# A change to a kernel

A Trainium2 kernel in Tile for eight cores. Each change is traced through the code before it is run; then its result is given, and at the end why.

## The inputs

From the reference program:

~~~python
kernel_name = 'mk_sandwich_d1_jaxref_r8_35c113'
~~~

The reference program's inputs, by name, type and shape, before any split over the cores:

~~~text
L0_attn_x: bfloat16 [2, 1024, 128]
L0_attn_Wq: bfloat16 [128, 128]
L0_attn_bq: bfloat16 [128]
L0_attn_Wk: bfloat16 [128, 128]
L0_attn_bk: bfloat16 [128]
L0_attn_Wv: bfloat16 [128, 128]
L0_attn_bv: bfloat16 [128]
L0_attn_Wo: bfloat16 [128, 128]
L0_attn_bo: bfloat16 [128]
L0_ffn_Wqkv: bfloat16 [6, 128, 3072]
L0_ffn_q_scale: bfloat16 [6, 64]
L0_ffn_k_scale: bfloat16 [6, 64]
L0_ffn_Wo: bfloat16 [6, 1024, 128]
L0_ffn_ln_g: bfloat16 [6, 128]
L0_ffn_ln_b: bfloat16 [6, 128]
L0_ffn_W1: bfloat16 [6, 128, 682]
L0_ffn_b1: bfloat16 [6, 682]
L0_ffn_W2: bfloat16 [6, 341, 128]
L0_ffn_b2: bfloat16 [6, 128]
~~~

## The kernel

This version passes the check below. Parts that the changes do not touch are left out, as marked.

~~~python
import numpy as np
import ml_dtypes
import concourse.bass as bass
import concourse.tile as tile
from concourse import mybir
BF = mybir.dt.bfloat16
F32 = mybir.dt.float32
I32 = mybir.dt.int32
A = mybir.AluOpType
AF = mybir.ActivationFunctionType
X = mybir.AxisListType.X
G = [list(range(8))]
DEPTH = 6
# ... lines 14 to 16 left out
def _consts():
# ... lines 18 to 21 left out
    ms0 = ms.copy()
# ... lines 23 to 28 left out
    mt0 = mt.copy()
    mt0[:32, :32] = NEG
    core = np.zeros((8, 128, 129), np.float32)
    for c in range(8):
        first = c % 4 == 0
        core[c, :, :64] = ms0 if first else ms
        core[c, :, 64:128] = mt0 if first else mt
        core[c, :, 128] = 0.0 if first else 1.0
    p = np.arange(128)
    com = {}
    com["ident"] = np.eye(128)
    com["center"] = np.eye(128) - 1.0 / 128
    com["mean"] = np.full((128, 128), 1.0 / 128)
    com["ms"] = ms
    com["mt"] = mt
    com["two"] = (p[:, None] // 64 == np.arange(2)[None, :]) * 1.0
    com["eye"] = (p[:, None] % 32 == np.arange(32)[None, :]) * 1.0
    for b in range(2):
        com[f"blk{b}"] = ((p[:, None] // 64 == p[None, :] // 64) & (p[:, None] // 32 % 2 == b)) * 1.0
    com["bd"] = (p[:, None] // 8 == np.arange(16)[None, :]) * 1.0
    offs, cols, o = {}, [], 0
    for k, v in com.items():
        offs[k] = (o, v.shape[1])
        o += v.shape[1]
        cols.append(v)
    if o % 2:
        cols.append(np.zeros((128, 1)))
# ... lines 56 to 59 left out
    fr = t[:, None] * inv[None]
    base = (half + 0.4 * 64) / (1.4 * 64)
    sc = base[None] ** ((t[:, None] - 512) / 16.0)
    cos, sin = np.cos(fr), np.sin(fr)
    cc = np.concatenate
    cos, sin = 256 * cos, 256 * sin
    rot = np.stack([
        8 * cc([cos * sc, cos * sc], 1), 8 * cc([sin * sc, -sin * sc], 1),
# ... lines 68 to 73 stand in the diff
    out = outs[0]
    core_np, com_np, OFF, rot_np = _consts()
    core_d = nc.inline_tensor(core_np, "c_core")
    com_d = nc.inline_tensor(com_np, "c_com")
    rot_d = nc.inline_tensor(rot_np, "c_rot")
    import contextlib
    st = contextlib.ExitStack()
    with st:
        cp = st.enter_context(tc.sbuf_pool(name="const", bufs=1))
        wp = st.enter_context(tc.sbuf_pool(name="work", bufs=2))
# ... lines 84 to 104 stand in the diff
        nc.scalar.dma_start(out=com[:], in_=com_d[:, :])
        c_ = {k: com[:, o:o + n] for k, (o, n) in OFF.items()}
        wr = cp.tile([128, 4, 128], BF, name="wr")
        for n, nm in enumerate(["Wq", "Wk", "Wv", "Wo"]):
            nc.sync.dma_start(out=wr[:, n, :], in_=ins["L0_attn_" + nm][:, :])
        bq = cp.tile([128, 1], BF, name="bq")
        nc.scalar.dma_start(out=bq[:], in_=ins["L0_attn_bq"][:].rearrange("(p o) -> p o", o=1))
        brow = cp.tile([1, 3, 128], BF, name="brow")
        for n, nm in enumerate(["bk", "bv", "bo"]):
            nc.scalar.dma_start(out=brow[:, n, :], in_=ins["L0_attn_" + nm][:].rearrange("(o d) -> o d", o=1))
        pid_s = nc.sync.partition_id()
        core = cp.tile([128, 129], BF, name="core")
        nc.sync.dma_start(out=core[:], in_=core_d[bass.ds(pid_s, 1), :, :].rearrange("o p f -> p (o f)"))
        rot = cp.tile([128, 2, 4, 64], F32, name="rot")
        nc.sync.dma_start(out=rot[:], in_=rot_d[bass.ds(pid_s, 1), :, :].rearrange("o (n p) (f d) -> p (o n) f d", p=128, f=4))
        qs = cp.tile([128, 2, DEPTH, 64], BF, name="qs")
        nc.scalar.dma_start(out=qs[:, 0], in_=ins["L0_ffn_q_scale"][:, :].rearrange("(o l) d -> o l d", o=1).to_broadcast([128, DEPTH, 64]))
        nc.scalar.dma_start(out=qs[:, 1], in_=ins["L0_ffn_k_scale"][:, :].rearrange("(o l) d -> o l d", o=1).to_broadcast([128, DEPTH, 64]))
        wqkv, wo, w1, w2 = [], [], [], []
        b1 = cp.tile([128, DEPTH, 2, 384], BF, name="b1")
        lng = cp.tile([128, DEPTH], BF, name="lng")
        lnb = cp.tile([128, DEPTH], BF, name="lnb")
        b2 = cp.tile([128, DEPTH], BF, name="b2")
        v.memset(b1[:], 0.0)
        for l in range(DEPTH):
            a = wqp.tile([128, 3072], BF, name="wqkv")
            b = cp.tile([128, 8, 128], BF, name=f"wo{l}")
# ... lines 132 to 135 left out
            wqkv.append(a); wo.append(b); w1.append(c); w2.append(d)
        for l in range(DEPTH):
            nc.sync.dma_start(out=wqkv[l][:], in_=ins["L0_ffn_Wqkv"][l])
            if l == 0:
                for nm, t in (("ln_g", lng), ("ln_b", lnb), ("b2", b2)):
                    nc.sync.dma_start(out=t[:], in_=ins["L0_ffn_" + nm][:, :].rearrange("l d -> d l"), allow_slow_non_contiguous=True)
                nc.sync.dma_start(out=b1[0:1, :, :, :341], in_=ins["L0_ffn_b1"][:, :].rearrange("(o l) (h f) -> o l h f", o=1, h=2))
            nc.sync.dma_start(out=wo[l][:], in_=ins["L0_ffn_Wo"][l].rearrange("(c p) d -> p c d", p=128))
            nc.sync.dma_start(out=w1[l][:, :, :341], in_=ins["L0_ffn_W1"][l].rearrange("p (h f) -> p h f", h=2))
            nc.sync.dma_start(out=w2[l][:, 0:2, :], in_=ins["L0_ffn_W2"][l, 0:256].rearrange("(c p) d -> p c d", p=128))
            nc.sync.dma_start(out=w2[l][:85, 2, :], in_=ins["L0_ffn_W2"][l, 256:341])
        identf = cp.tile([128, 128], F32, name="identf")
        v.tensor_copy(identf[:], c_["ident"])
        ones = cp.tile([128, 128], BF, name="ones")
        v.memset(ones[:], 1.0)
        eps5 = cp.tile([128, 1], F32, name="eps5")
        v.memset(eps5[:], 1e-5)
        flag = cp.tile([128, 1], F32, name="flag")
        v.tensor_copy(flag[:], core[:, 128:129])
        bqf = cp.tile([128, 1], F32, name="bqf")
        v.tensor_copy(bqf[:], bq[:])
        lngf = cp.tile([128, DEPTH], F32, name="lngf")
        lnbf = cp.tile([128, DEPTH], F32, name="lnbf")
        b2f = cp.tile([128, DEPTH], F32, name="b2f")
        for a, b in ((lngf, lng), (lnbf, lnb), (b2f, b2)):
            g.tensor_copy(a[:], b[:])
        tab = cp.tile([128, 2, 4, DEPTH, 64], BF, name="tab")
# ... lines 163 to 168 left out
        evx = cp.tile([128, 9, 1], BF, name="evx")
        evk = cp.tile([128, 9, 256], BF, name="evk")
        evh = cp.tile([128, 9, 33], BF, name="evh")
        for t in (evx, evk, evh):
            g.memset(t[:, 0, :], 0.0)
        vss = [[cp.tile([128, 16, 65], BF, name=f"vs{a}{b}") for b in range(2)] for a in range(2)]
        vts = [[cp.tile([128, 16, 65], BF, name=f"v{a}{b}") for b in range(2)] for a in range(2)]
# ... lines 176 to 178 left out
        pid_v = v.partition_id()
        def exchange(ev, src, p0, p1):
            with tc.collective(replica_groups=G, shared_outs=[ev[p0:p1, 1:9]], sems=1) as cc:
                inc = cc.remote_dma_broadcast_einops(ev[p0:p1, 1:9], src, remote_sem=cc.sems[0], repeat="R p f -> S p R f")
                cc.wait_inc(cc.sems[0], inc, acquire=[ev[p0:p1, 1:9]])
# ... lines 184 to 203 left out
        xn = wp.tile([128, 2, 128], BF, name="xn")
# ... lines 205 to 226 left out
        v.tensor_tensor(kvm[:], kvp[:, 0:128].rearrange("p (h e) -> p e h", h=16), c_["bd"][:, None, :].to_broadcast([128, 8, 16]), A.mult)
        kvs = wp.tile([128, 9], F32, name="kvs")
        v.tensor_reduce(kvs[:, 0:8], kvm[:], X, A.add)
        v.tensor_copy(kvs[:, 8:9], kvp[:, 128:129])
        evs = cp.tile([128, 8, 9], F32, name="evs")
        with tc.collective(replica_groups=G, shared_outs=[evs[:]], sems=1) as cc:
            inc = cc.remote_dma_broadcast_einops(evs[:], kvs[:], remote_sem=cc.sems[0], repeat="R p f -> S p R f")
            cc.wait_inc(cc.sems[0], inc, acquire=[evs[:]])
        qp = small("qp")
        te.matmul(qp[:, 0:256], wt[:, 0, :], xnT[:], start=True, stop=True)
# ... lines 237 to 239 left out
        s.activation(e[:], qp[:, 0:256], AF.Exp, bias=bqf[:])
        v.tensor_scalar(r[:], qp[:, 0:256], bqf[:], 0.0, A.add, A.max)
        v.scalar_tensor_tensor(phq[:], e[:], 1.0, r[:], A.min, A.add)
# ... lines 243 to 245 left out
        v.tensor_reduce(pick[:], evs[:].rearrange("p (b r) f -> p b f r", b=2), X, A.add)
        v.tensor_copy(kvt[:], pick[:, bass.ds(pid_v // 4, 1), :].rearrange("p o f -> p (o f)"))
        kbd = wp.tile([128, 16, 8], BF, name="kbd")
        v.tensor_tensor(kbd[:], kvt[:, None, 0:8].to_broadcast([128, 16, 8]), c_["bd"][:, :, None].to_broadcast([128, 16, 8]), A.mult)
        zbd = wp.tile([128, 16], BF, name="zbd")
        v.tensor_scalar(zbd[:], c_["bd"], kvt[:, 8:9], None, A.mult)
        x1 = cp.tile([128, 2, 128], F32, name="x1")
        lat = wp.tile([128, 2, 128], F32, name="lat")
        aos = [bank("ao"), bank("ao")]
        lob = wp.tile([128, 2, 128], BF, name="lob")
        for n in range(2):
            lo = small("lo")
            te.matmul(lo[:, 0:128], phq[:, n * 128:(n + 1) * 128], kbd[:].rearrange("p a b -> p (a b)"), start=True, stop=True)
            te.matmul(lo[:, 128:144], phq[:, n * 128:(n + 1) * 128], zbd[:], start=True, stop=True)
            nr = wp.tile([128, 16], F32, name="nr")
            v.tensor_scalar(nr[:], lo[:, 128:144], 1e-6, None, A.add)
            v.reciprocal(nr[:], nr[:])
            v.tensor_tensor(lob[:, n, :].rearrange("p (h e) -> p h e", h=16), lo[:, 0:128].rearrange("p (h e) -> p h e", h=16), nr[:, :, None].to_broadcast([128, 16, 8]), A.mult)
            pt = small("pt", BF)
            te.transpose(pt[:, 0:128], lob[:, n, :], c_["ident"])
            lot = wp.tile([128, 128], BF, name="lot")
            v.tensor_copy(lot[:], pt[:, 0:128])
            te.matmul(aos[n][:, 0:128], ones[0:1, :], brow[0:1, 2, :], start=True, stop=False)
            te.matmul(aos[n][:, 0:128], lot[:], wt[:, 3, :], start=False, stop=True)
        ln_tok(lambda n: aos[n][:, 0:128], lambda n: lat[:, n, :], "b")
        v.tensor_tensor(x1[:], lat[:], xin[:], A.add)
        x0 = wp.tile([128, 2, 128], F32, name="x0")
        ln_tok(lambda n: x1[:, n, :], lambda n: x0[:, n, :], "c")
        XF = cp.tile([128, 289], F32, name="XF")
        def lo_(t, n):
            return t[0:64, 32 + n * 128:32 + (n + 1) * 128]
        def up_(t, n):
            return t[64:128, 33 + n * 128:33 + (n + 1) * 128]
# ... lines 279 to 292 stand in the diff
            v.tensor_scalar(xb[64:128, 0:33], evh[64:128, bass.ds(pid_v, 1), :].rearrange("p o f -> p (o f)"), flag[64:128], None, A.mult)
            v.tensor_scalar(xb[0:64, 0:32], evh[0:64, bass.ds(pid_v, 1), 1:33].rearrange("p o f -> p (o f)"), flag[0:64], None, A.mult)
        xb = newx()
        for n in (1, 0):
            pt = small("ptf")
            te.transpose(pt[:, 0:128], x0[:, n, :], identf[:])
            v.tensor_copy(lo_(xb, n), pt[0:64, 0:128])
# ... lines 300 to 496 stand in the diff
            te.transpose(tl[:, 0:64], lo_(XF, n), identf[0:64, 0:64])
            te.transpose(tu[:, 0:64], up_(XF, n), identf[64:128, 64:128])
            v.tensor_copy(fs[:, n, 0:64], tl[:, 0:64])
            v.tensor_copy(fs[:, n, 64:128], tu[:, 0:64])
        fl = wp.tile([128, 2, 128], F32, name="fl")
        ln_tok(lambda n: fs[:, n, :], lambda n: fl[:, n, :], "d")
        ob = wp.tile([128, 256], BF, name="ob")
        v.tensor_tensor(ob[:], fl[:].rearrange("p a b -> p (a b)"), x1[:].rearrange("p a b -> p (a b)"), A.add)
        every = cp.tile([128, 8, 256], BF, name="every")
        with tc.collective(replica_groups=G, shared_outs=[every[:]], sems=1) as cc:
            inc = cc.remote_dma_broadcast_einops(every[:], ob[:], remote_sem=cc.sems[0], repeat="R p f -> S p R f")
            cc.wait_inc(cc.sems[0], inc, acquire=[every[:]])
        ov = out[:, :, :].flatten_outer_dims().rearrange("(r n p) d -> p r n d", r=8, p=128)
        for q in range(4):
            eng = nc.sync if q % 2 == 0 else nc.scalar
            eng.dma_start(out=ov[:, 2 * q:2 * q + 2], in_=every[:, 2 * q:2 * q + 2].rearrange("p r (n d) -> p r n d", n=2))
~~~

## The check

Each version is built for the chip and then run in the instruction-level simulator with its race detector on. The run must end, and the outputs must be finite and agree with the reference within bounds. A version can fail by a data race, a semaphore race, a deadlock, NaN or inf, wrong values, a read of memory that it has not written, or a refusal by the build. The simulator fills memory that was never written with NaN and refuses most reads of bytes that still belong to an earlier tile. Tile gives a tile its slot at its first write; tiles of one tag take their slots in the order in which the code first writes them, while other ready work may be reordered; a deadlock over slots is found when the kernel is built. The race detector takes semaphore waits and drains, with what follows from them, as order. Queue order serves between TensorE's matmuls and transposes, except in the row-tile case below; on another engine it does not order a compute instruction's write after an earlier compute instruction's read, whatever the distance. It also counts as data races, when nothing orders them, two engines on one PSUM bank and 32-partition quadrant, reads included; two matmuls from different row tiles of one tiling mode into one bank and quadrant; and two Pool instructions in which different Q7 cores both read or both write the same 16 partitions, the cores being counted from each operand's start partition. A wait on an engine's compute instruction covers its earlier compute instructions. Most reads of SBUF or PSUM bytes last written under another tensor's name are refused, padding included.

## Change 1, to the kernel above

~~~diff
--- before.py
+++ after.py
@@ -68,6 +68,108 @@
         cc([cos / sc, cos / sc], 1), cc([sin / sc, -sin / sc], 1)], 1)
     rot = rot.reshape(4, 256, 256).astype(np.float32)
     return core.astype(ml_dtypes.bfloat16), com, offs, cc([rot, rot], 0)
+LAT = {"PE": .18, "ACT": .14, "DVE": .13, "POOL": .1, "SP": .1, "NOP": 0.0}
+CLS = {"dq": 2, "tq": 3, "e": 3, "S": 2, "T": 2, "O": 3, "sm": 2, "f": 2, "h": 4}
+class Unit:
+    pass
+class Graph:
+    def __init__(self):
+        self.units, self.wr = [], {}
+    def unit(self, eng, dur, fn, r=(), w=(), alloc=(), free=(), cls=None, slots=0):
+        un = Unit()
+        un.eng, un.dur, un.fn, un.r, un.w, un.alloc, un.free, un.cls, un.slots = eng, dur, fn, list(r), list(w), list(alloc), list(free), cls, slots
+        un.i = len(self.units)
+        self.units.append(un)
+        for k in un.w:
+            self.wr.setdefault(k, []).append(un)
+        return un
+    def schedule(self):
+        for un in self.units:
+            un.deps = [d for k in un.r for d in self.wr[k]]
+            un.succ, un.banks, un.end = [], [], None
+        for un in self.units:
+            un.nd = len(set(d.i for d in un.deps))
+            for d in {d.i: d for d in un.deps}.values():
+                d.succ.append(un)
+        done, topo = [un for un in self.units if un.nd == 0], []
+        cnt = {un.i: un.nd for un in self.units}
+        while done:
+            un = done.pop()
+            topo.append(un)
+            for x in un.succ:
+                cnt[x.i] -= 1
+                if cnt[x.i] == 0:
+                    done.append(x)
+        assert len(topo) == len(self.units)
+        for un in reversed(topo):
+            un.prio = un.dur + LAT[un.eng] + max([x.prio for x in un.succ], default=0.0)
+        engs = ["PE", "ACT", "DVE", "POOL", "SP", "NOP"]
+        free_at = {e: 0.0 for e in engs}
+        ready = {e: [] for e in engs}
+        for un in self.units:
+            un.left, un.rt = un.nd, 0.0
+            if un.left == 0:
+                ready[un.eng].append(un)
+        banks = [(0.0, b) for b in range(8)]
+        held, bank_of, cls_of = {}, {}, {}
+        slot, blk, nblk = 0, 0.0, 256
+        order = []
+        n = 0
+        while n < len(self.units):
+            best = None
+            for e in engs:
+                for un in ready[e]:
+                    t = max(free_at[e], un.rt)
+                    if un.alloc:
+                        m = len(un.alloc)
+                        if held.get(un.cls, 0) + m > CLS[un.cls]:
+                            continue
+                        need = m + (0 if un.cls in ("sm", "e") else 2 - min(1, held.get("sm", 0)) - min(1, held.get("e", 0)))
+                        if len(banks) < need:
+                            continue
+                        t = max(t, sorted(banks)[m - 1][0])
+                    key = (t, -un.prio)
+                    if best is None or key < best[0]:
+                        best = (key, un, t)
+            assert best is not None, "no unit can run"
+            _, un, t = best
+            e = un.eng
+            ready[e].remove(un)
+            dur = un.dur
+            if un.slots:
+                per = dur / un.slots
+                tt = t
+                for _ in range(un.slots):
+                    if slot % nblk == 0:
+                        tt = max(tt, blk + 3.65)
+                        blk = tt
+                    slot += 1
+                    tt += per
+                dur = tt - t
+            un.start, un.end = t, t + dur
+            if e not in ("SP", "NOP"):
+                free_at[e] = un.end
+            if un.alloc:
+                banks.sort()
+                for k in un.alloc:
+                    _, b = banks.pop(0)
+                    bank_of[k], cls_of[k] = b, un.cls
+                    un.banks.append(b)
+                held[un.cls] = held.get(un.cls, 0) + len(un.alloc)
+            for k in un.free:
+                held[cls_of[k]] -= 1
+                banks.append((un.end + LAT[e], bank_of[k]))
+            for x in un.succ:
+                x.left -= 1
+                x.rt = max(x.rt, un.end + LAT[e])
+                if x.left == 0:
+                    ready[x.eng].append(x)
+            order.append(un)
+            n += 1
+        self.span = max(un.end for un in self.units)
+        self.busy = {e: sum(un.end - un.start for un in self.units if un.eng == e) for e in engs}
+        order.sort(key=lambda un: (un.start, un.i))
+        return order
 def kernel(tc, ins, outs):
     nc = tc.nc
     v, s, g, te = nc.vector, nc.scalar, nc.gpsimd, nc.tensor
@@ -84,21 +186,11 @@
         wqp = st.enter_context(tc.sbuf_pool(name="wqp", bufs=6))
         pa = st.enter_context(tc.psum_pool(name="pa", bufs=1))
         st.enter_context(nc.allow_low_precision("bf16 max"))
-        NB = {"dq": 2, "tq": 3, "e": 2, "ss": 1}
-        def bank(name, dt=F32, tag="tq"):
-            return pa.tile([128, 512 if dt == F32 else 1024], dt, name=name, tag=tag, bufs=NB[tag])
+        turn = [0]
+        def bank(name, dt=F32):
+            turn[0] += 1
+            return pa.tile([128, 512 if dt == F32 else 1024], dt, name=name, tag=f"b{turn[0] % 8}", bufs=1)
         small = bank
-        def weave(*gens):
-            gens = list(gens)
-            while gens:
-                for q in list(gens):
-                    try:
-                        next(q)
-                    except StopIteration:
-                        gens.remove(q)
-        def after(inst, prev):
-            if prev is not None:
-                tc.add_manual_dep(inst.ins, prev.ins.name, mybir.DependencyInfo(mybir.DependencyClass.NoSync, mybir.DependencyReason.DATA), reason="order")
         xin = cp.tile([128, 2, 128], BF, name="xin")
         nc.sync.dma_start(out=xin[:], in_=ins["L0_attn_x"][0].rearrange("(n p) d -> p n d", p=128))
         com = cp.tile([128, com_np.shape[1]], BF, name="com")
@@ -279,14 +371,14 @@
         def op_(t, n):
             return t[:, 32 + n * 128:32 + (n + 1) * 128]
         def newx():
-            return wp.tile([128, 289], BF, name="xb", bufs=3)
+            return wp.tile([128, 289], BF, name="xb", bufs=4)
         def send_x(xb):
-            xs = wp.tile([128, 1], BF, name="xsend", bufs=3)
+            xs = wp.tile([128, 1], BF, name="xsend", bufs=2)
             v.tensor_copy(xs[64:128, :], xb[64:128, 288:289])
             exchange(evx, xs[64:128, :], 64, 128)
             v.tensor_scalar(xb[64:128, 32:33], evx[64:128, bass.ds(pid_v, 1), :].rearrange("p o f -> p (o f)"), flag[64:128], None, A.mult)
         def send_halo(xb):
-            xs = wp.tile([128, 33], BF, name="xhalo", bufs=3)
+            xs = wp.tile([128, 33], BF, name="xhalo", bufs=2)
             v.tensor_copy(xs[64:128, :], xb[64:128, 256:289])
             v.tensor_copy(xs[0:64, :], xb[0:64, 255:288])
             exchange(evh, xs[:], 0, 128)
@@ -300,197 +392,326 @@
             v.tensor_copy(up_(xb, n), pt[64:128, 0:128])
             if n == 1:
                 send_halo(xb)
-        last_set = [None]
-        for l in range(DEPTH):
+        G_ = Graph()
+        TT, TS = v.tensor_tensor, v.tensor_scalar
+        wt_ = {}
+        def W_(key, shape, dt, name, bufs):
+            if key not in wt_:
+                wt_[key] = wp.tile(shape, dt, name=name, bufs=bufs)
+            return wt_[key]
+        def psum(b, nm, dt=F32):
+            return pa.tile([128, 512 if dt == F32 else 1024], dt, name=nm, tag=f"b{b}", bufs=1)
+        xbs = {(0, "a"): xb}
+        def X_(l, st):
+            if (l, st) not in xbs:
+                xbs[l, st] = XF if (l, st) == (DEPTH, "a") else newx()
+            return xbs[l, st]
+        pm = {}
+        def layer(l):
             W = wqkv[l]
-            qT = wp.tile([128, 8, 256], BF, name="qT")
-            kT = wp.tile([128, 8, 288], BF, name="kT")
-            vt = vts[l % 2]
-            vsh = vss[l % 2]
-            ys = {}
+            vt, vsh = vts[l % 2], vss[l % 2]
+            QT = lambda: W_(("qT", l), [128, 8, 256], BF, "qT", 2)
+            KT = lambda: W_(("kT", l), [128, 8, 288], BF, "kT", 2)
+            u = G_.unit
             def norms(n, hf):
-                xs = op_(xb, n)
-                sq = wp.tile([128, 8, 128], BF, name=f"sq{n}{hf}")
+                K = (l, n, hf)
                 for i in range(2):
-                    d = bank("dq", tag="dq")
+                    def f(bk, i=i):
+                        d = pm["dq", K, i] = psum(bk[0], "dq")
+                        for c in range(4):
+                            cc = hf * 8 + i * 4 + c
+                            te.matmul(d[:, c * 128:(c + 1) * 128], W[:, cc * 128:(cc + 1) * 128], op_(X_(l, "a"), n), start=True, stop=True)
+                    u("PE", .22, f, r=[("x", l, "a", n), ("xh", l, "a", n)], w=[("dq", K, i)], alloc=[("dq", K, i)], cls="dq", slots=8)
+                    def f(bk, i=i):
+                        sq = W_(("sq", K), [128, 8, 128], BF, f"sq{n}{hf}", 1)
+                        s.activation(sq[:, i * 4:i * 4 + 4].rearrange("p a b -> p (a b)"), pm["dq", K, i][:], AF.Square, scale=256.0)
+                    u("ACT", .48, f, r=[("dq", K, i)], w=[("sq", K)], free=[("dq", K, i)])
+                def f(bk):
+                    ss = pm["ss", K] = psum(bk[0], "ss")
+                    sq = wt_["sq", K]
+                    for c in range(8):
+                        te.matmul(ss[:, 2 * c:2 * c + 2], sq[:, c], c_["two"], start=True, stop=True)
+                u("PE", .35, f, r=[("sq", K)], w=[("ss", K)], alloc=[("ss", K)], cls="sm", slots=16)
+                def f(bk):
+                    y = W_(("y", K), [128, 16], F32, f"y{n}{hf}", 2)
+                    TS(y[:], pm["ss", K][:, 0:16], 1e-24 * 65536.0, None, A.max)
+                u("DVE", .08, f, r=[("ss", K)], w=[("y0", K)], free=[("ss", K)])
+                def f(bk):
+                    s.activation(wt_["y", K][:], wt_["y", K][:], AF.Ln)
+                u("ACT", .11, f, r=[("y0", K), ("LE", l)], w=[("y1", K)])
+                def f(bk):
+                    s.activation(wt_["y", K][:], wt_["y", K][:], AF.Exp, scale=-0.5)
+                u("ACT", .11, f, r=[("y1", K)], w=[("y", K)])
+            def rope(n, hf, k):
+                K = (l, n, hf)
+                R = (l, n, hf, k)
+                i = 2 * hf + k
+                TA, TB = tab[:, n, 2 * hf, l], tab[:, n, 2 * hf + 1, l]
+                def f(bk):
+                    t = pm["tq", R] = psum(bk[0], "tq")
+                    te.matmul(t[:], op_(X_(l, "a"), n), W[:, i * 512:(i + 1) * 512], start=True, stop=True)
+                u("PE", .27, f, r=[("x", l, "a", n), ("xh", l, "a", n)], w=[("tq", R)], alloc=[("tq", R)], cls="tq", slots=2)
+                def f(bk):
+                    qn = W_(("qn", R), [128, 8, 64], BF, "qn", 6)
+                    TT(qn[:], pm["tq", R][:].rearrange("p (h d) -> p h d", h=8), wt_["y", K][:, k * 8:k * 8 + 8, None].to_broadcast([128, 8, 64]), A.mult)
+                u("DVE", .60, f, r=[("tq", R), ("y", K)], w=[("qn", R)], free=[("tq", R)])
+                def f(bk):
+                    uu = W_(("u", R), [128, 8, 64], BF, "u", 6)
+                    TT(uu[:], wt_["qn", R][:], TA[:, None, :].to_broadcast([128, 8, 64]), A.mult)
+                u("DVE", .33, f, r=[("qn", R)], w=[("u", R)])
+                for b in range(2):
+                    def f(bk, b=b):
+                        w = W_(("w", R), [128, 8, 64], BF, "w", 6)
+                        TT(w[:, :, 32 - 32 * b:64 - 32 * b], wt_["qn", R][:, :, 32 * b:32 * b + 32], TB[:, None, 32 * b:32 * b + 32].to_broadcast([128, 8, 32]), A.mult)
+                    u("DVE", .20, f, r=[("qn", R)], w=[("w", R)])
+                def f(bk):
+                    e = pm["e", R] = psum(bk[0], "e")
+                    uf, wf = wt_["u", R][:].rearrange("p h d -> p (h d)"), wt_["w", R][:].rearrange("p h d -> p (h d)")
                     for c in range(4):
-                        cc = hf * 8 + i * 4 + c
-                        te.matmul(d[:, c * 128:(c + 1) * 128], W[:, cc * 128:(cc + 1) * 128], xs, start=True, stop=True)
-                    s.activation(sq[:, i * 4:i * 4 + 4].rearrange("p a b -> p (a b)"), d[:], AF.Square, scale=256.0)
-                ss = bank("ss", tag="ss")
-                for c in range(8):
-                    te.matmul(ss[:, 2 * c:2 * c + 2], sq[:, c], c_["two"], start=True, stop=True)
-                y = wp.tile([128, 16], F32, name=f"y{hf}")
-                v.tensor_scalar(y[:], ss[:, 0:16], 1e-24 * 65536.0, None, A.max)
-                after(s.activation(y[:], y[:], AF.Ln), last_set[0])
-                s.activation(y[:], y[:], AF.Exp, scale=-0.5)
-                ys[n, hf] = y
-            def rope(n, hf, k):
-                xs = op_(xb, n)
-                y = ys[n, hf]
-                t = bank("tq", tag="tq")
-                i = 2 * hf + k
-                te.matmul(t[:], xs, W[:, i * 512:(i + 1) * 512], start=True, stop=True)
-                qn = wp.tile([128, 8, 64], BF, name="qn", bufs=4)
-                v.tensor_tensor(qn[:], t[:].rearrange("p (h d) -> p h d", h=8), y[:, k * 8:k * 8 + 8, None].to_broadcast([128, 8, 64]), A.mult)
-                u = wp.tile([128, 8, 64], BF, name="u", bufs=4)
-                w = wp.tile([128, 8, 64], BF, name="w", bufs=4)
-                TA, TB = tab[:, n, 2 * hf, l], tab[:, n, 2 * hf + 1, l]
-                v.tensor_tensor(u[:], qn[:], TA[:, None, :].to_broadcast([128, 8, 64]), A.mult)
-                for b in range(2):
-                    (g if k == 1 else v).tensor_tensor(w[:, :, 32 - 32 * b:64 - 32 * b], qn[:, :, 32 * b:32 * b + 32], TB[:, None, 32 * b:32 * b + 32].to_broadcast([128, 8, 32]), A.mult)
-                e = bank("e", tag="e")
-                uf, wf = u[:].rearrange("p h d -> p (h d)"), w[:].rearrange("p h d -> p (h d)")
-                for c in range(4):
-                    te.matmul(e[:, c * 128:(c + 1) * 128], wf[:, c * 128:(c + 1) * 128], c_["ident"], start=True, stop=False)
-                    te.matmul(e[:, c * 128:(c + 1) * 128], uf[:, c * 128:(c + 1) * 128], c_["ident"], start=False, stop=True)
-                dst = (qT[:, 4 * k:4 * k + 4, n * 128:(n + 1) * 128] if hf == 0 else kT[:, 4 * k:4 * k + 4, 32 + n * 128:32 + (n + 1) * 128])
-                s.copy(dst, e[:].rearrange("p (c t) -> p c t", c=4))
-            def vee(xs, dst):
+                        te.matmul(e[:, c * 128:(c + 1) * 128], uf[:, c * 128:(c + 1) * 128], c_["ident"], start=True, stop=False)
+                        te.matmul(e[:, c * 128:(c + 1) * 128], wf[:, c * 128:(c + 1) * 128], c_["ident"], start=False, stop=True)
+                u("PE", .50, f, r=[("u", R), ("w", R)], w=[("e", R)], alloc=[("e", R)], cls="e", slots=16)
+                def f(bk):
+                    dst = (QT()[:, 4 * k:4 * k + 4, n * 128:(n + 1) * 128] if hf == 0 else KT()[:, 4 * k:4 * k + 4, 32 + n * 128:32 + (n + 1) * 128])
+                    s.copy(dst, pm["e", R][:].rearrange("p (c t) -> p c t", c=4))
+                u("ACT", .48, f, r=[("e", R)], w=[("qk", K)], free=[("e", R)])
+            def vee(nm, xr, dst, rd):
                 for k in range(2):
-                    t = bank("tv", tag="tq")
-                    te.matmul(t[:], xs, W[:, 2048 + k * 512:2048 + (k + 1) * 512], start=True, stop=True)
-                    s.copy(dst[:, 8 * k:8 * k + 8, 0:64], t[:].rearrange("p (h d) -> p h d", h=8))
+                    def f(bk, k=k):
+                        t = pm["tv", l, nm, k] = psum(bk[0], "tv")
+                        te.matmul(t[:], xr(), W[:, 2048 + k * 512:2048 + (k + 1) * 512], start=True, stop=True)
+                    u("PE", .27, f, r=rd, w=[("tv", l, nm, k)], alloc=[("tv", l, nm, k)], cls="tq", slots=2)
+                    def f(bk, k=k):
+                        s.copy(dst[:, 8 * k:8 * k + 8, 0:64], pm["tv", l, nm, k][:].rearrange("p (h d) -> p h d", h=8))
+                    u("ACT", .48, f, r=[("tv", l, nm, k)], w=[(nm, l)], free=[("tv", l, nm, k)])
             norms(1, 1)
             norms(0, 1)
             norms(1, 0)
-            rope(1, 1, 0)
-            rope(1, 1, 1)
-            ksend = wp.tile([128, 8, 32], BF, name="ksend")
-            g.tensor_copy(ksend[:], kT[:, :, 256:288])
-            exchange(evk, ksend[:].rearrange("p a b -> p (a b)"), 0, 128)
-            rope(0, 1, 0)
-            rope(0, 1, 1)
             norms(0, 0)
-            rope(1, 0, 0)
-            rope(1, 0, 1)
-            vee(op_(xb, 1), vt[1])
-            nc.sync.dma_start(out=vsh[1][32:128], in_=vt[1][0:96])
-            vee(op_(xb, 0), vt[0])
-            nc.sync.dma_start(out=vsh[1][0:32], in_=vt[0][96:128])
-            rope(0, 0, 0)
-            rope(0, 0, 1)
-            vee(xb[:, 0:128], vsh[0])
-            v.tensor_scalar(kT[:, :, 0:32], evk[:, bass.ds(pid_v, 1), :].rearrange("p o (a b) -> p (o a) b", a=8), flag[:], None, A.mult)
-            xb2 = newx()
+            for n, hf in ((1, 1), (0, 1), (1, 0), (0, 0)):
+                rope(n, hf, 0)
+                rope(n, hf, 1)
+            vee("v1", lambda: op_(X_(l, "a"), 1), vt[1], [("x", l, "a", 1), ("xh", l, "a", 1)])
+            vee("v0", lambda: op_(X_(l, "a"), 0), vt[0], [("x", l, "a", 0), ("xh", l, "a", 0)])
+            vee("s0", lambda: X_(l, "a")[:, 0:128], vsh[0], [("x", l, "a", 0), ("xh", l, "a", 0)])
+            def f(bk):
+                nc.sync.dma_start(out=vsh[1][32:128], in_=vt[1][0:96])
+            u("SP", 2.2, f, r=[("v1", l)], w=[("s1", l)])
+            def f(bk):
+                nc.sync.dma_start(out=vsh[1][0:32], in_=vt[0][96:128])
+            u("SP", 2.2, f, r=[("v0", l)], w=[("s1", l)])
+            def f(bk):
+                ksend = W_(("ksend", l), [128, 8, 32], BF, "ksend", 2)
+                g.tensor_copy(ksend[:], KT()[:, :, 256:288])
+                exchange(evk, ksend[:].rearrange("p a b -> p (a b)"), 0, 128)
+            u("POOL", 3.2, f, r=[("qk", (l, 1, 1))], w=[("evk", l)])
+            def f(bk):
+                TS(KT()[:, :, 0:32], evk[:, bass.ds(pid_v, 1), :].rearrange("p o (a b) -> p (o a) b", a=8), flag[:], None, A.mult)
+            u("DVE", .2, f, r=[("evk", l)], w=[("kh", l)])
             def att(n):
+                N = (l, n)
                 MS = c_["ms"] if n == 1 else core[:, 0:64]
                 MT = c_["mt"] if n == 1 else core[:, 64:128]
-                S, T = [], []
+                kd = [("qk", (l, n, 0)), ("qk", (l, n, 1)), ("qk", (l, 0, 1)) if n == 1 else ("kh", l)]
+                def f(bk):
+                    qT, kT = QT(), KT()
+                    S = []
+                    for r in range(2):
+                        S_ = pm["S", N, r] = psum(bk[r], "S")
+                        S4 = S_[:].rearrange("p (c k) -> p c k", c=8)
+                        te.matmul(S4, c_["ident"], MS[:, None, :].to_broadcast([128, 8, 64]), start=True, stop=True)
+                        S.append(S4)
+                    for c in range(8):
+                        for w in range(4):
+                            for r in range(2):
+                                o = n * 128 + 32 * w
+                                te.matmul(S[r][32 * w:32 * w + 32, c], qT[64 * r:64 * r + 64, c, o:o + 32], kT[64 * r:64 * r + 64, c, o:o + 64], start=False, stop=True, skip_group_check=True)
+                u("PE", 1.0, f, r=kd, w=[("S", N)], alloc=[("S", N, 0), ("S", N, 1)], cls="S", slots=132)
+                def f(bk):
+                    qT, kT = QT(), KT()
+                    T = []
+                    for r in range(2):
+                        T_ = pm["T", N, r] = psum(bk[r], "T")
+                        T5 = T_[:].rearrange("p (c z k) -> p c z k", c=8, z=2)
+                        te.matmul(T5.rearrange("p c z k -> p c (z k)"), c_["ident"], MT[:, None, :].to_broadcast([128, 8, 64]), start=True, stop=True)
+                        T.append(T5)
+                    for c in range(8):
+                        for w in range(4):
+                            o = n * 128 + 32 * w
+                            H = slice(64 * (w // 2), 64 * (w // 2) + 64)
+                            for r in range(2):
+                                R = slice(64 * r, 64 * r + 64)
+                                te.matmul(T[r][H, c, w % 2], kT[R, c, o:o + 64], qT[R, c, o:o + 32], start=False, stop=True, skip_group_check=True)
+                u("PE", 1.0, f, r=kd + [("S", N)], w=[("T", N)], alloc=[("T", N, 0), ("T", N, 1)], cls="T", slots=132)
                 for r in range(2):
-                    S_ = bank("S", tag="dq")
-                    S4 = S_[:].rearrange("p (c k) -> p c k", c=8)
-                    te.matmul(S4, c_["ident"], MS[:, None, :].to_broadcast([128, 8, 64]), start=True, stop=True)
-                    S.append(S4)
-                for c in range(8):
-                    for w in range(4):
-                        for r in range(2):
-                            o = n * 128 + 32 * w
-                            te.matmul(S[r][32 * w:32 * w + 32, c], qT[64 * r:64 * r + 64, c, o:o + 32], kT[64 * r:64 * r + 64, c, o:o + 64], start=False, stop=True, skip_group_check=True)
-                yield
-                for r in range(2):
-                    T_ = bank("T", tag="e")
-                    T5 = T_[:].rearrange("p (c z k) -> p c z k", c=8, z=2)
-                    te.matmul(T5.rearrange("p c z k -> p c (z k)"), c_["ident"], MT[:, None, :].to_broadcast([128, 8, 64]), start=True, stop=True)
-                    T.append(T5)
-                for c in range(8):
-                    for w in range(4):
-                        o = n * 128 + 32 * w
-                        G_ = slice(64 * (w // 2), 64 * (w // 2) + 64)
-                        for r in range(2):
-                            R = slice(64 * r, 64 * r + 64)
-                            te.matmul(T[r][G_, c, w % 2], kT[R, c, o:o + 64], qT[R, c, o:o + 32], start=False, stop=True, skip_group_check=True)
-                PT = []
-                for r in range(2):
-                    mp = wp.tile([128, 8], BF, name="mp", bufs=4)
-                    v.tensor_reduce(mp[:], S[r], X, A.max, negate=True)
-                    mx = wp.tile([128, 8, 32], BF, name="mx", bufs=4)
-                    v.tensor_tensor(mx[:], mp[:, :, None].to_broadcast([128, 8, 32]), c_["eye"][:, None, :].to_broadcast([128, 8, 32]), A.mult)
-                    for b in range(2):
-                        te.matmul(T[r][:, :, b], c_[f"blk{b}"], mx[:], start=False, stop=True, skip_group_check=True)
-                    P_ = wp.tile([128, 8, 2, 32], BF, name="PT", bufs=4)
-                    s.activation(P_[:].rearrange("p c z k -> p (c z k)"), T[r].rearrange("p c z k -> p (c z k)"), AF.Exp)
-                    PT.append(P_)
-                yield
-                O = [bank("O", tag="tq") for _ in range(3)]
-                On = wp.tile([128, 16, 64], BF, name="On")
-                Onf = On[:].rearrange("p h d -> p (h d)")
-                rd = wp.tile([128, 16, 1], F32, name="rd")
-                OT = wp.tile([128, 8, 128], BF, name="OT")
+                    def f(bk, r=r):
+                        mp = W_(("mp", N, r), [128, 8], BF, "mp", 4)
+                        v.tensor_reduce(mp[:], pm["S", N, r][:].rearrange("p (c k) -> p c k", c=8), X, A.max, negate=True)
+                    u("DVE", .6, f, r=[("S", N)], w=[("mp", N, r)], free=[("S", N, r)])
+                    def f(bk, r=r):
+                        mx = W_(("mx", N, r), [128, 8, 32], BF, "mx", 4)
+                        TT(mx[:], wt_["mp", N, r][:, :, None].to_broadcast([128, 8, 32]), c_["eye"][:, None, :].to_broadcast([128, 8, 32]), A.mult)
+                    u("DVE", .33, f, r=[("mp", N, r)], w=[("mx", N, r)])
+                    def f(bk, r=r):
+                        T5 = pm["T", N, r][:].rearrange("p (c z k) -> p c z k", c=8, z=2)
+                        for b in range(2):
+                            te.matmul(T5[:, :, b], c_[f"blk{b}"], wt_["mx", N, r][:], start=False, stop=True, skip_group_check=True)
+                    u("PE", .27, f, r=[("mx", N, r), ("T", N)], w=[("F", N, r)], slots=4)
+                    def f(bk, r=r):
+                        P_ = W_(("PT", N, r), [128, 8, 2, 32], BF, "PT", 4)
+                        s.activation(P_[:].rearrange("p c z k -> p (c z k)"), pm["T", N, r][:], AF.Exp)
+                    u("ACT", .48, f, r=[("F", N, r)], w=[("PT", N)], free=[("T", N, r)])
+                hs = (0, 6, 12, 16)
                 for b in range(3):
-                    m = (7, 7, 2)[b]
-                    for hh in range(m):
-                        h = 7 * b + hh
-                        for w in range(4):
-                            P = slice(32 * w, 32 * w + 32)
-                            G_ = slice(64 * (w // 2), 64 * (w // 2) + 64)
-                            vv = vsh[n] if w % 2 == 0 else vt[n]
-                            te.matmul(O[b][P, hh * 65:hh * 65 + 65], PT[h % 2][G_, h // 2, w % 2], vv[G_, h], start=(hh == 0), stop=True, skip_group_check=True)
-                    O3 = O[b][:, 0:m * 65].rearrange("p (h d) -> p h d", d=65)
-                    v.reciprocal(rd[:, 7 * b:7 * b + m], O3[:, :, 64:65])
-                    v.tensor_tensor(On[:, 7 * b:7 * b + m], O3[:, :, 0:64], rd[:, 7 * b:7 * b + m].to_broadcast([128, m, 64]), A.mult)
-                ot = bank("ot", BF, tag="e")
-                for lo, hi in ((0, 3), (3, 7), (7, 8)):
-                    for c in range(lo, hi):
-                        te.transpose(ot[:, c * 128:(c + 1) * 128], Onf[:, c * 128:(c + 1) * 128], c_["ident"])
-                    s.copy(OT[:, lo:hi].rearrange("p c t -> p (c t)"), ot[:, lo * 128:hi * 128])
-                wop = bank("wop", tag="ss")
-                for c in range(8):
-                    te.matmul(wop[:, 0:128], wo[l][:, c, :], OT[:, c, :], start=(c == 0), stop=(c == 7))
-                v.tensor_tensor(lo_(xb2, n), wop[0:64, 0:128], lo_(xb, n), A.add)
-                v.tensor_tensor(up_(xb2, n), wop[64:128, 0:128], up_(xb, n), A.add)
-                if n == 1:
-                    send_x(xb2)
-                yield
-            a1, a0 = att(1), att(0)
-            for q in (a1, a1, a0, a1, a0, a0):
-                next(q, None)
-            fin_l = l == DEPTH - 1
-            xb3 = XF if fin_l else newx()
-            lnexp, gelus = [], []
+                    h0, h1 = hs[b], hs[b + 1]
+                    m = h1 - h0
+                    def f(bk, b=b, h0=h0, m=m):
+                        O = pm["O", N, b] = psum(bk[0], "O")
+                        PT = [wt_["PT", N, r] for r in range(2)]
+                        for hh in range(m):
+                            h = h0 + hh
+                            for w in range(4):
+                                P = slice(32 * w, 32 * w + 32)
+                                H = slice(64 * (w // 2), 64 * (w // 2) + 64)
+                                vv = vsh[n] if w % 2 == 0 else vt[n]
+                                te.matmul(O[P, hh * 65:hh * 65 + 65], PT[h % 2][H, h // 2, w % 2], vv[H, h], start=(hh == 0), stop=True, skip_group_check=True)
+                    u("PE", .08 * m, f, r=[("PT", N), (f"v{n}", l), (f"s{n}", l)], w=[("O", N, b)], alloc=[("O", N, b)], cls="O", slots=8 * m)
+                    def f(bk, b=b, h0=h0, h1=h1, m=m):
+                        rd = W_(("rd", N, b), [128, 6, 1], F32, "rd", 6)
+                        v.reciprocal(rd[:, 0:m], pm["O", N, b][:, 0:m * 65].rearrange("p (h d) -> p h d", d=65)[:, :, 64:65])
+                    u("DVE", .11, f, r=[("O", N, b)], w=[("rd", N, b)])
+                    def f(bk, b=b, h0=h0, h1=h1, m=m):
+                        On = W_(("On", N, b), [128, 6, 64], BF, "On", 6)
+                        TT(On[:, 0:m], pm["O", N, b][:, 0:m * 65].rearrange("p (h d) -> p h d", d=65)[:, :, 0:64], wt_["rd", N, b][:, 0:m].to_broadcast([128, m, 64]), A.mult)
+                    u("DVE", .06 + m * .067, f, r=[("rd", N, b)], w=[("On", N, b)], free=[("O", N, b)])
+                    def f(bk, b=b, m=m):
+                        ot = pm["ot", N, b] = psum(bk[0], "ot", BF)
+                        On = wt_["On", N, b][:].rearrange("p h d -> p (h d)")
+                        for c in range(m // 2):
+                            te.transpose(ot[:, c * 128:(c + 1) * 128], On[:, c * 128:(c + 1) * 128], c_["ident"])
+                    u("PE", .033 * m, f, r=[("On", N, b)], w=[("ot", N, b)], alloc=[("ot", N, b)], cls="e", slots=m)
+                    def f(bk, b=b, m=m):
+                        OT = W_(("OT", N, b), [128, 3, 128], BF, "OT", 6)
+                        s.copy(OT[:, 0:m // 2].rearrange("p c t -> p (c t)"), pm["ot", N, b][:, 0:m * 64])
+                    u("ACT", .05 + m * .053, f, r=[("ot", N, b)], w=[("OT", N)], free=[("ot", N, b)])
+                def f(bk):
+                    wop = pm["wop", N] = psum(bk[0], "wop")
+                    for c in range(8):
+                        te.matmul(wop[:, 0:128], wo[l][:, c, :], wt_["OT", N, c // 3][:, c % 3, :], start=(c == 0), stop=(c == 7))
+                u("PE", .45, f, r=[("OT", N)], w=[("wop", N)], alloc=[("wop", N)], cls="sm", slots=16)
+                def f(bk):
+                    TT(up_(X_(l, "b"), n), pm["wop", N][64:128, 0:128], up_(X_(l, "a"), n), A.add)
+                u("DVE", .2, f, r=[("wop", N)], w=[("x", l, "b", n)])
+                def f(bk):
+                    TT(lo_(X_(l, "b"), n), pm["wop", N][0:64, 0:128], lo_(X_(l, "a"), n), A.add)
+                u("DVE", .2, f, r=[("wop", N)], w=[("x", l, "b", n)], free=[("wop", N)])
+            att(1)
+            att(0)
+            halo("b", l)
+            last = l == DEPTH - 1
             def ffn(n):
-                xs = op_(xb2, n)
-                f = bank("f", tag="e")
-                te.matmul(f[:, 0:128], c_["center"], xs, start=True, stop=True)
-                xsq = wp.tile([128, 128], BF, name="xsq")
-                s.activation(xsq[:], f[:, 0:128], AF.Square)
-                yield
-                te.matmul(f[:, 128:256], c_["mean"], xsq[:], start=True, stop=True)
-                rs = wp.tile([128, 128], F32, name="rsf")
-                s.activation(rs[:], f[:, 128:256], AF.Ln, bias=eps5[:])
-                lnexp.append(s.activation(rs[:], rs[:], AF.Exp, scale=-0.5))
-                yield
-                xn = wp.tile([128, 128], BF, name="xnf")
-                v.tensor_tensor(xn[:], f[:, 0:128], rs[:], A.mult)
-                v.tensor_scalar(xn[:], xn[:], lngf[:, l:l + 1], lnbf[:, l:l + 1], A.mult, A.add)
-                yield
-                hh = [bank("ha", tag="tq"), bank("hg", tag="dq")]
+                N = (l, n)
+                def f(bk):
+                    ff = pm["f", N] = psum(bk[0], "f")
+                    te.matmul(ff[:, 0:128], c_["center"], op_(X_(l, "b"), n), start=True, stop=True)
+                u("PE", .07, f, r=[("x", l, "b", n), ("xh", l, "b", n)], w=[("f", N)], alloc=[("f", N)], cls="f", slots=2)
+                def f(bk):
+                    xsq = W_(("xsq", N), [128, 128], BF, "xsq", 2)
+                    s.activation(xsq[:], pm["f", N][:, 0:128], AF.Square)
+                u("ACT", .16, f, r=[("f", N)], w=[("xsq", N)])
+                def f(bk):
+                    te.matmul(pm["f", N][:, 128:256], c_["mean"], wt_["xsq", N][:], start=True, stop=True)
+                u("PE", .07, f, r=[("xsq", N)], w=[("var", N)], slots=2)
+                def f(bk):
+                    rs = W_(("rs", N), [128, 128], F32, "rsf", 2)
+                    s.activation(rs[:], pm["f", N][:, 128:256], AF.Ln, bias=eps5[:])
+                u("ACT", .25, f, r=[("var", N)], w=[("rs0", N)])
+                def f(bk):
+                    s.activation(wt_["rs", N][:], wt_["rs", N][:], AF.Exp, scale=-0.5)
+                u("ACT", .20, f, r=[("rs0", N)], w=[("rs", N), ("lnexp", l)])
+                def f(bk):
+                    xn = W_(("xn", N), [128, 128], BF, "xnf", 2)
+                    TT(xn[:], pm["f", N][:, 0:128], wt_["rs", N][:], A.mult)
+                u("DVE", .20, f, r=[("rs", N)], w=[("xn0", N)], free=[("f", N)])
+                def f(bk):
+                    xn = wt_["xn", N]
+                    TS(xn[:], xn[:], lngf[:, l:l + 1], lnbf[:, l:l + 1], A.mult, A.add)
+                u("DVE", .22, f, r=[("xn0", N)], w=[("xn", N)])
                 for i in (1, 0):
+                    def f(bk, i=i):
+                        hh = pm["h", N, i] = psum(bk[0], "h")
+                        for c in range(3):
+                            te.matmul(hh[:, c * 128:(c + 1) * 128], b1[:, l, i, c * 128:(c + 1) * 128], ones[:], start=True, stop=False)
+                            te.matmul(hh[:, c * 128:(c + 1) * 128], w1[l][:, i, c * 128:(c + 1) * 128], wt_["xn", N][:], start=False, stop=True)
+                    u("PE", .36, f, r=[("xn", N)], w=[("h", N, i)], alloc=[("h", N, i)], cls="h", slots=12)
+                def f(bk):
+                    ge = W_(("ge", N), [128, 384], BF, "ge", 2)
+                    s.activation(ge[:], pm["h", N, 1][:, 0:384], AF.Gelu)
+                first = n == 1
+                u("ACT", .37 + (1.28 if first else 0), f, r=[("h", N, 1), ("lnexp", l)] + ([] if first else [("ge", (l, 1))]), w=[("ge", N)], free=[("h", N, 1)])
+                def f(bk):
+                    pr = W_(("pr", N), [128, 384], BF, "pr", 2)
+                    TT(pr[:], pm["h", N, 0][:, 0:384], wt_["ge", N][:], A.mult)
+                u("DVE", .47, f, r=[("ge", N), ("h", N, 0)], w=[("pr", N)], free=[("h", N, 0)])
+                def f(bk):
+                    f2 = pm["f2", N] = psum(bk[0], "f2")
                     for c in range(3):
-                        te.matmul(hh[i][:, c * 128:(c + 1) * 128], b1[:, l, i, c * 128:(c + 1) * 128], ones[:], start=True, stop=False)
-                        te.matmul(hh[i][:, c * 128:(c + 1) * 128], w1[l][:, i, c * 128:(c + 1) * 128], xn[:], start=False, stop=True)
-                yield
-                ge = wp.tile([128, 384], BF, name="ge")
-                gg = s.activation(ge[:], hh[1][:, 0:384], AF.Gelu)
-                for e in lnexp:
-                    after(gg, e)
-                gelus.append(gg)
-                pr = wp.tile([128, 384], BF, name="pr")
-                v.tensor_tensor(pr[:], hh[0][:, 0:384], ge[:], A.mult)
-                yield
-                f = bank("f2", tag="ss")
-                for c in range(3):
-                    te.matmul(f[:, 256:384], w2[l][:, c, :], pr[:, c * 128:(c + 1) * 128], start=(c == 0), stop=(c == 2))
-                v.scalar_tensor_tensor(lo_(xb3, n), f[0:64, 256:384], b2f[0:64, l:l + 1], lo_(xb2, n), A.add, A.add)
-                v.scalar_tensor_tensor(up_(xb3, n), f[64:128, 256:384], b2f[64:128, l:l + 1], up_(xb2, n), A.add, A.add)
-                if n == 1 and not fin_l:
-                    send_halo(xb3)
-                yield
-            weave(ffn(1), ffn(0))
-            last_set[0] = s.preload_act_table_set("natural_log_exp_and_others")
-            for e in gelus:
-                after(last_set[0], e)
-            xb = xb3
+                        te.matmul(f2[:, 0:128], w2[l][:, c, :], wt_["pr", N][:, c * 128:(c + 1) * 128], start=(c == 0), stop=(c == 2))
+                u("PE", .2, f, r=[("pr", N)], w=[("f2", N)], alloc=[("f2", N)], cls="sm", slots=6)
+                def f(bk):
+                    v.scalar_tensor_tensor(up_(X_(l + 1, "a"), n), pm["f2", N][64:128, 0:128], b2f[64:128, l:l + 1], up_(X_(l, "b"), n), A.add, A.add)
+                u("DVE", .26, f, r=[("f2", N)], w=[("x", l + 1, "a", n)])
+                def f(bk):
+                    v.scalar_tensor_tensor(lo_(X_(l + 1, "a"), n), pm["f2", N][0:64, 0:128], b2f[0:64, l:l + 1], lo_(X_(l, "b"), n), A.add, A.add)
+                u("DVE", .26, f, r=[("f2", N)], w=[("x", l + 1, "a", n)], free=[("f2", N)])
+            ffn(1)
+            ffn(0)
+            def f(bk):
+                s.preload_act_table_set("natural_log_exp_and_others")
+            u("ACT", 1.28, f, r=[("ge", (l, 1)), ("ge", (l, 0))], w=[("LE", l + 1)])
+            if not last:
+                halo("a", l + 1)
+        def halo(st, l):
+            u = G_.unit
+            K = ("xhalo", l, st)
+            u("NOP", 0, None, r=[("x", l, st, 0)], w=[("xh", l, st, 1)])
+            def f(bk):
+                x = X_(l, st)
+                if st == "a":
+                    xs = W_(K, [128, 33], BF, "xhalo", 2)
+                    v.tensor_copy(xs[64:128, :], x[64:128, 256:289])
+                    v.tensor_copy(xs[0:64, :], x[0:64, 255:288])
+                else:
+                    xs = W_(K, [128, 1], BF, "xsend", 2)
+                    v.tensor_copy(xs[64:128, :], x[64:128, 288:289])
+            u("DVE", .16 if st == "a" else .08, f, r=[("x", l, st, 1)], w=[K])
+            def f(bk):
+                xs = wt_[K]
+                if st == "a":
+                    exchange(evh, xs[:], 0, 128)
+                else:
+                    exchange(evx, xs[64:128, :], 64, 128)
+            u("POOL", 2.2, f, r=[K], w=[("ev",) + K])
+            def f(bk):
+                x = X_(l, st)
+                if st == "a":
+                    TS(x[64:128, 0:33], evh[64:128, bass.ds(pid_v, 1), :].rearrange("p o f -> p (o f)"), flag[64:128], None, A.mult)
+                    TS(x[0:64, 0:32], evh[0:64, bass.ds(pid_v, 1), 1:33].rearrange("p o f -> p (o f)"), flag[0:64], None, A.mult)
+                else:
+                    TS(x[64:128, 32:33], evx[64:128, bass.ds(pid_v, 1), :].rearrange("p o f -> p (o f)"), flag[64:128], None, A.mult)
+            u("DVE", .28 if st == "a" else .14, f, r=[("ev",) + K], w=[("xh", l, st, 0)])
+        for n in range(2):
+            G_.unit("NOP", 0, None, w=[("x", 0, "a", n)])
+            G_.unit("NOP", 0, None, w=[("xh", 0, "a", n)])
+        G_.unit("NOP", 0, None, w=[("LE", 0)])
+        for l in range(DEPTH):
+            layer(l)
+        order = G_.schedule()
+        E_ = mybir.EngineType
+        with tc.manual_schedule(engines={E_.PE, E_.Activation, E_.DVE}):
+            for un in order:
+                if un.fn is not None:
+                    un.fn(un.banks)
         fs = wp.tile([128, 2, 128], F32, name="fs")
         for n in range(2):
             tl, tu = bank("tl"), bank("tu")
~~~

### Trace

1. Hunks in order.
 - `LAT`, `CLS`, `Graph`: a host-side list scheduler choosing unit order and PSUM bank numbers 0 to 7.
 - `bank`: tags `dq/tq/e/ss` become round-robin `b0..b7`, one slot each; `weave` and `after` go.
 - `newx` bufs 3 to 4; `xsend`, `xhalo` 3 to 2.
 - Layer loop: rewritten as units; tiles come through `W_`, banks through `psum`; heads split 6/6/4 instead of 7/7/2; `On`, `OT`, `rd` per group; all rope `w` products on VectorE.
 - `halo` replaces `send_x`/`send_halo` in the loop; the sorted order is emitted under `tc.manual_schedule` for PE, Activation, DVE.

2. Closures. Does a late-bound loop variable reach the wrong tile? `norms` binds `i=i`, `rope` `b=b`, `vee` `k=k`, `att` `r=r` and `b, h0, h1, m`, `ffn` `i=i`. `K`, `N`, `R`, `n`, `hf` are locals of one call, and `W`, `vt`, `vsh` of one `layer(l)`. `halo` is defined after `layer` but before the first `layer(l)` call. Each name resolves properly.

3. Dependency keys. `self.wr[k]` raises if no unit writes k. For l=0, the NOPs write `("x",0,"a",n)`, `("xh",0,"a",n)` and `("LE",0)`. For l=3, `halo("a", 3)` from layer 2 writes `xh` 0 and 1, and `ffn` of layer 2 writes `("x",3,"a",n)`. For l=5, `halo("a",6)` is skipped, and nothing reads `("xh",6,...)`. `s1` has two SP writers, and `v1`, `v0`, `s0`, `kh` each exist. No missing key.

4. Emission order. `order.sort(key=lambda un: (un.start, un.i))`: can a reader precede its writer? A successor's `rt` is at least `un.end + LAT[e]`; every unit with a function has positive duration and latency, so the start is strictly later. NOPs have `fn` None and only pass on times. Emission is topological, and Tile derives its semaphores from it.

5. Bank release. Could a bank be handed on before its last reader? `T` is released by the Exp, after `F`; `O` by the `On` product, which needs `rd`; `f` by `xn0`, after `var` and `rs0`; `h` by `ge` and `pr`. The delicate place is `wop`: `up_` and `lo_` both read it and only `lo_` has `free`. Both last .2 with the same successors, so priorities tie; `key < best[0]` is strict and `up_` was appended to `ready` first, so it is taken first. `f2` has the same shape with .26 twice. The next owner starts no earlier than `un.end + LAT[e]` of the releasing unit.

6. Bank supply. Can "no unit can run" fire? Classes other than `sm` and `e` must leave two banks, less one for each of these two that already holds a bank. With `dq` 2, `tq` 3 and `sm` 1 held, two remain; `dq` is released by Square, `ss` by a max, both without needing another bank, and `y` then frees `tq`. `S` frees by `mp`, `T` by mp, mx, F, Exp, none allocating. `O` frees on DVE alone, while `ot` and `wop` are `e` and `sm`. `ge` waits for both `lnexp`: with `h` of n=1 holding two, `f` of n=0 needs one plus the reserve, which eight banks cover. Norms of layer l+1 need `x` of n=0 through `xh`, hence after both `ffn`, so `tq` cannot wait on an `LE` behind held `h`. No stuck state appears.

7. SBUF slots are not modelled by `Graph`. Can a fixed queue order deadlock? `qn`, `u`, `w` have 6 slots for 8 ropes a layer. A seventh must precede the first rope's last reader to jam. `tq` limits un-normalised projections to 3, and VectorE spends .6 + .33 + .2 + .2 = 1.33 per rope, against .50 for PE's `e` unit and ACT .48; `e` units drain faster than DVE fills, and earlier ropes lead to the same attention. Six cover the lag, by estimate, not by complete simulation. `mp`, `mx`, `PT` use exactly 4 per layer; `rd`, `On`, `OT` exactly 6. `sq{n}{hf}` has one slot, its next writer a layer later. `xb` holds X(l,a), X(l,b), X(l+1,a), X(l+1,b); the fifth reuses X(l,a), whose readers finished before layer l+1 attention.

8. Attention indices. Heads 0–5, 6–11, 12–15: 6·65 = 390 and 4·65 = 260 fp32 columns, inside 512. Transposes give 3, 3, 2 chunks; `wop` uses `c // 3`, `c % 3`: c=0 to (0,0), c=4 to (1,1), c=7 to (2,1). All written. `rd[:, 0:m]` and `On[:, 0:m]` match, and for m=4 only 256 columns are transposed and copied.

9. `start=(hh == 0)` in each O quadrant: the Trainium skill's PSUM page says the clear covers the bank on the written quadrants, and later matmuls overwrite where bits are clear. Each w owns one quadrant, so columns of hh>0 overwrite. Row tiles: w=0,1 use rows 0–63 into quadrants 0,1; w=2,3 use rows 64–127 into quadrants 2,3. In `S` and `T`, r picks both row tile and bank. Within one tile, no two row tiles of one tiling mode meet in a quadrant of one bank.

10. Rope sums: `uf` now starts and `wf` accumulates; both DVE halves write all of `w` before `e` reads it. Starting column block c clears only bits of finished blocks.

11. Halo. `op_(x,1)` needs column 160 of the upper half, written by n=0; the NOP `xh` 1 waits for it. `op_(x,0)` needs column 32, and `s0` columns 0–127; both wait on `xh` 0. Sent columns 255:288 and 256:289 belong to n=1. `kh` fills `kT[:, :, 0:32]` before n=0 scores; n=1 uses `("qk",(l,0,1))` for columns 128–159.

12. Tables and removed `after`: `ge` reads both `lnexp`, `LE` reads both `ge`, `y1` reads `LE`; Activation is held to emission order.

13. Round-robin `bank` outside the loop: `aos` take two tags, then lo, pt, lo, pt four more; no wrap before use. `ln_tok` and lines 205–226 are not printed. SBUF: `sq` falls 16 to 8 KiB, rope tiles grow 6 KiB, so no net pressure.

14. Forecast: no fault established. The riskiest access is the shared `wop`/`f2` bank with release on `lo_`, closed by the tie rule in `if best is None or key < best[0]`. The remaining risk is the unmodelled SBUF slots under fixed queue order and the unprinted users of `bank`.

Verdict before the run: it passes the check (chance of passing: 75 in 100).

### Result

The version passed the check.

## Why change 1 passed

A near version was refused by the build:

~~~text
ValueError: Not enough space for pool "wqp" with 36 kb per partition, max_allocated=0 in MemoryType.SB. There was 31.3125 kb per partition left
Pool allocated at kernel.py:204
~~~

From that version to this one:

~~~diff
--- before.py
+++ after.py
@@ -424,5 +424,5 @@
                     u("PE", .22, f, r=[("x", l, "a", n), ("xh", l, "a", n)], w=[("dq", K, i)], alloc=[("dq", K, i)], cls="dq", slots=8)
                     def f(bk, i=i):
-                        sq = W_(("sq", K), [128, 8, 128], BF, f"sq{n}{hf}", 2)
+                        sq = W_(("sq", K), [128, 8, 128], BF, f"sq{n}{hf}", 1)
                         s.activation(sq[:, i * 4:i * 4 + 4].rearrange("p a b -> p (a b)"), pm["dq", K, i][:], AF.Square, scale=256.0)
                     u("ACT", .48, f, r=[("dq", K, i)], w=[("sq", K)], free=[("dq", K, i)])
~~~

The easiest place to break was SBUF space, and `sq` decides it. The tile `[128, 8, 128]` in BF takes 2 KiB per partition and has four names from `f"sq{n}{hf}"`. Two slots each make 16 KiB; one slot each makes 8 KiB. The near version, with 2, left 31.3125 KiB where `wqp` needs 6 · 3072 · 2 bytes = 36 KiB, so it was 4.6875 KiB short. The last argument `1` returns 8 KiB: 39.3125 KiB is left and 3.3125 KiB remains. The rule is the message's: a pool must fit in what is left.

The change needs that saving because it also grows `qn`, `u` and `w` from 4 to 6 slots (6 KiB), `xb` from 3 to 4, and `On` and `OT` by 512 bytes each.

One slot per `sq` name is also safe. Its next writer is the Square of layer l+1, which follows the `dq` matmuls, and their unit reads `("xh", l + 1, "a", n)`. For n=1 that key comes from `r=[("x", l, st, 0)]`, and for n=0 from a halo unit behind the n=1 output. Those outputs come only after attention, which needs every `y` and so every `ss` matmul of layer l. The emission order therefore never places the write ahead of its readers.

The trace in hindsight. Step 13 held the deciding count: "`sq` falls 16 to 8 KiB, rope tiles grow 6 KiB", both recounted as right. It stopped short of a sum: with `xb`, `y`, `On` and `OT` included, the printed tiles shrink by only about 0.2 KiB, and the near message shows that 3.3125 KiB is left. Step 14 named the `wop`/`f2` bank as the riskiest place instead of space. Step 7 rested on "by estimate" for the six rope slots, and steps 13 and 14 on unprinted users of `bank`; the pass settles both for the build and the simulator. The chip: not run.

To carry over. When a rewrite deepens some tags of a nearly full SBUF pool, multiply bytes by names by slots for every changed tile without `tag=` and sum them; where no `tag=` is given, a tile name built from loop indices multiplies its slot count by the number of names.
